# A change to a kernel

A Trainium2 kernel in raw Bass. Each change is traced through the code before it is run; then its result is given, and at the end why.

## The inputs

The reference program's inputs, by name, type and shape:

~~~text
x: float32 [64, 128, 128]
adj: float32 [64, 128, 128]
nodemask: bool [64, 128]
L0_gnn_W1: float32 [128, 128]
L0_gnn_b1: float32 [128]
L0_gnn_W2: float32 [128, 128]
L0_gnn_b2: float32 [128]
L0_gnn_eps: float32 [1]
L1_gnn_W: float32 [128, 256]
L1_gnn_b: float32 [128]
L2_gnn_weight: float32 [128, 128]
L2_gnn_bias: float32 [128]
L3_gnn_W1: float32 [256, 128]
L3_gnn_b1: float32 [128]
L3_gnn_W2: float32 [128, 128]
L3_gnn_b2: float32 [128]
L3_gnn_gamma: float32 [128]
L3_gnn_beta: float32 [128]
~~~

## The kernel

This version passes the check below. Parts that the changes do not touch are left out, as marked.

~~~python
import concourse.bass as bass
from concourse import mybir
from contextlib import ExitStack
from functools import partial
P = 128
B = 64
GROUP = 2
GROUPS = B // GROUP
SLOTS = 4
ROUNDS = GROUPS // SLOTS
PERIOD = 24.2
APART = PERIOD / SLOTS
AGES1 = 4
UNITS = GROUPS
PERIOD3 = 16.6
GW = GROUP * P
ELL = 4
CSR = 2
SLOT_W = ELL * P
CSR_W = CSR * P
# ... lines 21 to 30 left out
def gnn_stack(nc, x_d, a_d, at_d, mask_d, diag_d, front_d, back_d, eps_d, a_g, at_g, out_d):
# ... lines 32 to 41 left out
    with ctx:
        def sb(name, shape, dt=f32):
            return ctx.enter_context(nc.sbuf_tensor(name, shape, dt))
        def sem(name):
            return ctx.enter_context(nc.semaphore(name))
# ... lines 47 to 68 left out
        ident3 = sb("ident3", [P, ELL - 1, P], f32r)
        odd = sb("odd", [P, ELL - 1, P], bf16)
        place = sb("place", [P, ELL])
        listed_i = sb("listed_i", [P, CSR], i32)
        listed = sb("listed", [P, CSR])
# ... lines 74 to 87 left out
        bias3 = sb("bias3", [P, ELL, P], bf16)
# ... lines 89 to 106 left out
        std = [[sb(f"std{l}_{k}", [P, GROUP]) for k in K4] for l in range(3)]
# ... lines 108 to 124 left out
        fits = sb("fits", [P, GROUPS, GROUP * (ELL + CSR)])
# ... lines 126 to 132 left out
        TE = [sb(f"TE{q}", [P, GROUP, ELL - 1, P], f32r) for q in K2]
# ... lines 134 to 136 left out
        S = [sb(f"S{q}", [P, GROUP, CSR_W], f32r) for q in K2]
        T = [sb(f"T{q}", [P, GROUP, CSR_W], f32r) for q in K2]
        ST = [sb(f"ST{q}", [P, GROUP * CSR, P]) for q in K2]
        hE = [sb(f"hE{g}", [P, SLOT_W]) for g in K2]
        hC = sb("hC", [P, GROUP * CSR_W])
        sqE = [sb(f"sqE{g}", [P, ELL, P]) for g in K2]
        sqC = sb("sqC", [P, GROUP * CSR, P])
        unlike = [sb(f"unlike{q}", [P, GROUP, P], bf16) for q in K2]
        ROWS3 = 2 * ELL + GROUP * CSR
        ssum = [sb(f"ssum{q}", [P, ROWS3]) for q in K2]
        esd = [sb(f"esd{q}", [P, ROWS3]) for q in K2]
        erstd = [sb(f"erstd{q}", [P, ROWS3]) for q in K2]
        wE = [sb(f"wE{q}", [P, ROWS3]) for q in K2]
        ym = [sb(f"ym{q}", [P, GROUP, ELL, P]) for q in K2]
        yC = [sb(f"yC{q}", [P, GROUP * CSR, P]) for q in K2]
        half = sb("half", [P, GROUP, 2, P])
        accE = [sb(f"accE{q}", [P, GROUP, P]) for q in K2]
        tot = [sb(f"tot{q}", [P, GROUP, P]) for q in K2]
# ... lines 155 to 161 left out
        y4 = [sb(f"y4{q}", [P, GROUP, P]) for q in K2]
# ... lines 163 to 165 left out
        bank = [ctx.enter_context(nc.psum_tensor(f"bank{n}", [P, 512], f32)) for n in range(8)]
# ... lines 167 to 191 left out
        YC_ps = spans(bank[5])
# ... lines 193 to 208 left out
        aWS, ayn, ahT = ym[0][:, 0, 0:TILES, :], yC[0][:, 0:TILES, :], hE[0][:, 0:CH]
        assum, aesd, aerstd = ssum[0][:, 0:TILES], esd[0][:, 0:TILES], erstd[0][:, 0:TILES]
        aosb, agout, atout, ay4 = accE[0][:, 0, :], tot[0][:, 0, :], tout[0][:, 0, :], y4[0][:, 0, :]
        aA, aAT, rest, nz = (hC[:, i * P:(i + 1) * P] for i in range(4))
        rank, pos32, acc, goff = sqC[:, 0, :], sqC[:, 1, :], sqC[:, 2, :], orstd[1][:, 0:1]
        s_eps = sem("epsilon_loaded")
        s_fill = sem("vector_fills_done")
        s_front = sem("first_constants_loaded")
        s_const = sem("const_loaded")
        s_mask = sem("mask_loaded")
        s_diag = sem("diag_loaded")
        s_setp = sem("pool_setup_done")
        s_diff = sem("diagonal_of_diff")
        s_ident = sem("identities_placed")
        s_v = sem("vector_setup_steps")
        s_scaled = sem("scaled_identity_ready")
        s_bias = sem("biases_split")
        s_tables = sem("edge_tables_ready")
        s_center = sem("layer2_centered")
        x_loaded = [sem(f"x_loaded{k}") for k in K4]
        a_loaded = [sem(f"a_loaded{k}") for k in K4]
        at_loaded = [sem(f"at_loaded{k}") for k in K4]
        names = ["a0_ready", "ai_done", "ad_ready", "sums_psum", "sums_ready", "hole_found", "found_ready", "rdeg_ready", "rsq_ready", "dis0_done", "dis_ready",
                 "ot_ready", "unlike_done", "hT_psum", "hT_ready", "u_psum", "rT_ready", "y_psum",
                 "t0_done", "stats0", "var0", "std0", "rstd0", "x1_ready",
                 "xT_psum", "xT_ready", "p_psum", "p_ready", "q_psum", "z_done",
                 "t1_done", "stats1", "var1", "std1", "rstd1", "x2_ready",
                 "gT_psum", "gT_ready", "o_psum", "xb_ready",
                 "t2_done", "stats2", "var2", "std2", "rstd2", "mean1", "shift1", "x3_ready",
                 "x3T_psum", "x3T_ready", "hh_psum", "hh_ready", "res_ready"]
        s = {n: sem(n) for n in names}
        stored = [sem(f"group_stored{k}") for k in K4]
        ot_stored = [sem(f"ot_stored{k}") for k in K4]
        cnt_ready = sem("cnt_ready")
        count_psum = sem("count_psum")
        most_done = sem("most_done")
        off_ready = sem("off_ready")
        most_ready = sem("most_ready")
        got_loaded = [sem(f"got_loaded{q}") for q in K2]
        gh_loaded = [sem(f"gh_loaded{q}") for q in K2]
        gres_loaded = [sem(f"gres_loaded{q}") for q in K2]
        names3 = ["QT_psum", "TE_ready", "Qp_ready", "begun_ready", "S_psum", "S_ready", "V_psum", "T_ready", "ST_psum", "ST_ready",
                  "split_up", "split_done", "hs_ready", "HE0_psum", "HE1_psum", "HC_psum", "hE0_ready", "hE1_ready", "hC_ready",
                  "YE0_psum", "YE1_psum", "YC_psum", "sqE0_ready", "sqE1_ready", "sqC_ready", "ssE0_ready", "ssE1_ready", "ssC_ready",
                  "esd_ready", "erstd_ready", "wE_ready", "ymE0_ready", "ymE1_ready", "yC_ready", "O_psum", "half_done", "accE_ready",
# ... lines 254 to 259 stand in the diff
                  "ssum_ready", "sd_ready", "rstd_done", "yn_ready", "O_psum", "acc_done", "O_ready", "gamma_done", "t_done", "stats_done",
                  "var_ready", "ostd_ready", "orstd_done", "out_ready"]
        a = {n: b[m] for n, m in zip(anames, names3)}
        a["stored"] = sem("graph_stored")
        def after(engine, name, n):
            engine.wait_ge(a[name], UNITS + n)
        SLOT_STORED = ROUNDS * 2 * 16 + 1
        def staggered(stages, r, counts, ages):
            times = [(at + APART * k, i, k) for i, (at, _) in enumerate(stages) for k in K4]
            for at, i, k in sorted((at % PERIOD, i, k) for at, i, k in times):
                age = int((stages[i][0] + APART * k) // PERIOD)
                assert age < AGES1
                if age in ages:
                    stages[i][1](k, r - age, counts[age][k])
        def count(r):
            return [SLOTS * r + k + 1 for k in K4]
        def is_last(r):
            return isinstance(r, int) and r == ROUNDS - 1
        def rounds(engine, stages, once=(), counted=()):
            def all_counts(r):
                return [count(r - age) for age in range(AGES1)]
            plan = [(at, 0, i, 0, stage) for i, (at, stage) in enumerate(once)]
            for i, (at, stage) in enumerate(stages):
                for k in K4:
# ... lines 284 to 293 left out
        def wait_past(engine, semaphore, n):
            if not isinstance(n, int) or n > 0:
                engine.wait_ge(semaphore, n)
        T3 = {"idx": 0, "T": 2.44, "spu": 3.82, "hs": 6.51, "beg": 7.08, "Qp": 7.27, "rows": 8.02, "spl": 8.21, "kS": 11.23, "V": 11.89,
              "g0": 12.34, "T2": 14.04, "r0": 14.78, "cols": 15.16, "gc": 15.34, "kST": 15.55, "g1": 15.81, "rc": 16.63, "r1": 17.9,
              "m0": 18.3, "mc": 19.24, "s0": 19.26, "m1": 19.31, "sqc": 20.27, "d0": 20.97, "s1": 21.21, "dc": 21.5, "d1": 23.51,
              "std": 23.58, "rec": 24.31, "w": 25.33, "x0": 25.58, "yn": 25.84, "x1": 25.92, "a1": 28.54, "a2": 29.78, "sc": 31.11,
              "tot": 33.56, "gm": 33.91, "rs": 34.76, "st": 35.78, "ag": 37.68, "fstd": 38.76, "frec": 41.49, "om": 43.47, "sh": 46.57,
              "app": 49.01}
        AGES = 4
        START3, EARLY, CATCH, COUNTED = 216.0, 5.0, 25.0, 217.0
        def at_end(u):
            return isinstance(u, int) and u == UNITS - 1
# ... lines 307 to 329 left out
        def units(engine, stages, counted=()):
            last = UNITS // 2 - 1
# ... lines 332 to 346 left out
        def _(sp):
# ... lines 348 to 380 left out
                sp.dma_start(run(gOT[q][:, :, :]), ot_s[bass.ds(u, 1), :, :].rearrange("o p c -> p (o c)")).then_inc(got_loaded[q], 16)
            def load_h(u, q):
                sp.dma_start(run(gH[q][:, :, :]), hh_s[bass.ds(u, 1), :, :].rearrange("o p c -> p (o c)")).then_inc(gh_loaded[q], 16)
            def load_res(u, q):
                sp.dma_start(run(gRES[q][:, :, :]), res_s[bass.ds(u, 1), :, :].rearrange("o p c -> p (o c)")).then_inc(gres_loaded[q], 16)
            def first_units():
                for q in K2:
                    sp.wait_ge(ot_stored[q], 17)
                    load_ot(q, q)
                for q in K2:
                    sp.wait_ge(stored[q], 33)
                    load_h(q, q)
                    load_res(q, q)
            def next_ot(q, u, count):
                if not isinstance(u, int) or u < UNITS - 2:
                    sp.wait_ge(b["QT_psum"], count())
                    load_ot(u + 2, q)
            def next_h(q, u, count):
                if not isinstance(u, int) or u < UNITS - 2:
                    sp.wait_ge(b["split_done"], count())
                    sp.wait_ge(b["hs_ready"], count())
                    load_h(u + 2, q)
            def next_res(q, u, count):
                if not isinstance(u, int) or u < UNITS - 2:
# ... lines 405 to 411 stand in the diff
            edge_stages = [(T3["idx"] + 0.5, next_ot), (max(T3["spl"], T3["hs"]) + 1.5, next_h), (T3["rs"] + 0.8, next_res), (T3["app"] + 1.0, store)]
            rounds(sp, dense_stages)
            passage(dense_stages, edge_stages, once=[(ROUNDS // 2 * PERIOD + PERIOD * 3, first_units)])
            units(sp, edge_stages)
            for k in K4:
                sp.wait_ge(stored[k], SLOT_STORED)
                sp.wait_ge(ot_stored[k], ROUNDS * 16 + 1)
            sp.wait_ge(most_ready, 1)
            fullest = sp.value_load(most_i[0:1, 0:1], min_val=0, max_val=P * P)
            with sp.If(fullest > CAPACITY):
                for q in K2:
                    sp.wait_ge(out_stored[q], UNITS // 2 * 16 + 1)
                def load_adj(g):
                    sp.dma_start(aA[:, :], a_g[bass.ds(g, 1), :, :].rearrange("o p c -> p (o c)")).then_inc(a["A_loaded"], 16)
                load_adj(0)
                with sp.Fori(1, B) as g:
                    after(sp, "counted", g)
                    load_adj(g)
                after(sp, "counted", B)
                def graph(p, h, g):
                    load_adj(g)
                    sp.dma_start(gH[0][:, h, :], hh_s[bass.ds(p, 1), :, h * 2 * P:(h + 1) * 2 * P].rearrange("o p c -> p (o c)")).then_inc(a["in_loaded"], 16)
                    sp.dma_start(aAT[:, :], at_g[bass.ds(g, 1), :, :].rearrange("o p c -> p (o c)")).then_inc(a["in_loaded"], 16)
                    sp.dma_start(gRES[0][:, h, :], res_s[bass.ds(p, 1), :, h * P:(h + 1) * P].rearrange("o p c -> p (o c)")).then_inc(a["res_loaded"], 16)
                    after(sp, "out_ready", g + 1)
                    sp.dma_start(out_d[bass.ds(g, 1), :, :].rearrange("o p c -> p (o c)"), ay4).then_inc(a["stored"], 16)
                every_graph(sp, graph)
                sp.wait_ge(a["stored"], 16 * B + 1)
            for q in K2:
                sp.wait_ge(out_stored[q], UNITS // 2 * 16 + 1)
        @block.gpsimd
        def _(pool):
# ... lines 444 to 453 left out
            nc.gpsimd.iota(listed_i[:, :], pattern=[[P, CSR]], base=0, channel_multiplier=1)
# ... lines 455 to 475 left out
            def scale_adj(k, r, n):
                pool.wait_ge(s["ai_done"], n)
                pool.wait_ge(s["dis_ready"], n)
                nc.gpsimd.tensor_tensor(AD[k][:, :, :], AD[k][:, :, :], spread_cols(dis[:, k, :]), ALU.mult).then_inc(s["ad_ready"], 1)
# ... lines 480 to 494 left out
            def negate_mean(k, r, n):
                pool.wait_ge(s["var1"], n)
                wait_past(pool, s["shift1"], n - SLOTS)
                nc.gpsimd.tensor_tensor(mean1[k][:, :], mv[1][k][:, :, 0], minus[:, :], ALU.mult).then_inc(s["mean1"], 1)
            def make_shift(k, r, n):
# ... lines 500 to 502 left out
                nc.gpsimd.tensor_tensor(shift1[k][:, :], mean1[k][:, :], rstd[1][k][:, :], ALU.mult).then_inc(s["shift1"], 1)
            def add_bias2(k, r, n):
                if isinstance(r, int) and r == 0:
# ... lines 506 to 525 left out
            def add_halves(q, u, count):
                if at_end(u):
# ... lines 528 to 531 left out
            def add_pairs(q, u, count):
                if at_end(u):
# ... lines 534 to 537 left out
            def times_gamma(q, u, count):
                if at_end(u):
                    return
                pool.wait_ge(b["tot_ready"], count())
                nc.gpsimd.tensor_tensor(tot[q][:, :, :], tot[q][:, :, :], spread_rows(C["gamma"]), ALU.mult).then_inc(b["gout_done"], 1)
            def add_residual(q, u, count):
                if at_end(u):
# ... lines 545 to 547 left out
                wait_past(pool, b["out_ready"], count(2))
                nc.gpsimd.tensor_tensor(tout[q][:, :, :], tot[q][:, :, :], gRES[q][:, :, :], ALU.add).then_inc(b["tout_ready"], 1)
            def weights(q, u, count):
                if at_end(u):
                    return
                if isinstance(u, int) and u == 0:
# ... lines 554 to 557 left out
                wait_past(pool, b["yC_ready"], count(2))
                nc.gpsimd.tensor_tensor(wE[q][:, :], erstd[q][:, :], fits[:, bass.ds(u, 1), :].rearrange("p o d -> p (o d)"), ALU.mult).then_inc(b["wE_ready"], 1)
            def out_mean(q, u, count):
                pool.wait_ge(b["omv_ready"], count())
                wait_past(pool, b["oshift_ready"], count(2))
                nc.gpsimd.tensor_tensor(omean[q][:, :], omv[q][:, :, 0], minus[:, :], ALU.mult).then_inc(b["omean_ready"], 1)
            def out_shift(q, u, count):
                pool.wait_ge(b["omean_ready"], count())
                pool.wait_ge(b["orstd_done"], count())
                wait_past(pool, b["out_ready"], count(2))
                nc.gpsimd.tensor_tensor(oshift[q][:, :], omean[q][:, :], orstd[q][:, :], ALU.mult).then_inc(b["oshift_ready"], 1)
            dense_stages = [(3.9, add_scaled), (20.34, add_identity), (20.37, mark_edges), (26.78, find_holes), (28.51, keep_counts), (33.57, negate_mean),
                     (34.21, make_shift), (34.26, guard_root), (35.9, scale_adj), (37.09, add_bias2), (48.2, residual)]
            edge_stages = [(T3["spl"], split_lower), (T3["hs"], add_ends), (T3["a1"], add_halves), (T3["a2"], add_pairs), (T3["gm"], times_gamma),
                      (T3["rs"], add_residual), (T3["w"], weights), (T3["om"], out_mean), (T3["sh"], out_shift)]
# ... lines 573 to 577 left out
            with pool.If(fullest > CAPACITY):
                def graph(p, h, g):
# ... lines 580 to 591 left out
                    nc.gpsimd.tensor_tensor(agout, aosb, C["gamma"], ALU.mult).then_inc(a["gamma_done"], 1)
# ... lines 593 to 597 left out
        def _(act):
# ... lines 599 to 612 left out
            def ln_std(layer):
                def stage(k, r, n):
                    act.wait_ge(s[f"var{layer}"], n)
                    nc.scalar.activation(std[layer][k][:, :], mv[layer][k][:, :, 1], ACT.Sqrt, bias=eps_col[:, 0:1]).then_inc(s[f"std{layer}"], 1)
                return stage
            def evict(src, dst, wait, done, func=ACT.Copy, **kw):
# ... lines 619 to 626 left out
            def keep_sums(k, r, n):
# ... lines 628 to 631 left out
                nc.scalar.activation(sums[:, k, :, :], sums_ps, ACT.Copy).then_inc(s["sums_ready"], 1)
            def apply1(k, r, n):
                act.wait_ge(s["shift1"], n)
                for g in range(GROUP):
                    last = nc.scalar.activation(xn[1][k][:, g, :], t[1][k][:, g, :], ACT.Identity, bias=shift1[k][:, g:g + 1],
                                                scale=rstd[1][k][:, g:g + 1])
                last.then_inc(s["x2_ready"], 1)
            def apply2(k, r, n):
                act.wait_ge(s["rstd2"], n)
                for g in range(GROUP):
                    last = nc.scalar.activation(xn[2][k][:, g, :], t[2][k][:, g, :], ACT.Copy, scale=rstd[2][k][:, g:g + 1])
                last.then_inc(s["x3_ready"], 1)
            def keep_hh(k, r, n):
                act.wait_ge(stored[k], 32 * r + 1)
                act.wait_ge(s["hh_psum"], n)
                nc.scalar.activation(hh[k][:, :, :], hh_ps, ACT.Copy).then_inc(s["hh_ready"], 1)
# ... lines 648 to 650 left out
            def identities():
                nc.scalar.activation(ident3[:, :, :], ident[:, :].unsqueeze(1).to_broadcast([P, ELL - 1, P]), ACT.Copy).then_inc(s_ident, 1)
# ... lines 653 to 658 left out
            def split_upper(q, u, count):
# ... lines 660 to 662 left out
                nc.scalar.activation(gHu[q][:, :, :], gH[q][:, :, :], ACT.Copy).then_inc(b["split_up"], 1)
            def keep_Q(q, u, count):
                if isinstance(u, int) and u == 0:
# ... lines 666 to 671 left out
            def keep_S(q, u, count):
                act.wait_ge(b["S_psum"], count())
                wait_past(act, b["HC_psum"], count(2))
                nc.scalar.activation(S[q][:, :, :], SV_ps, ACT.Copy).then_inc(b["S_ready"], 1)
            def keep_ST(q, u, count):
                act.wait_ge(b["ST_psum"], count())
                wait_past(act, b["O_psum"], count(2))
                nc.scalar.activation(ST[q][:, :, :], ST_ps, ACT.Copy).then_inc(b["ST_ready"], 1)
            def hidden_ell(g):
                def stage(q, u, count):
                    act.wait_ge(b[f"HE{g}_psum"], count())
                    wait_past(act, b[f"YE{g}_psum"], count(1))
                    nc.scalar.activation(hE[g][:, :], HE_ps, ACT.Relu, bias=C["L3_b1"]).then_inc(b[f"hE{g}_ready"], 1)
                return stage
            def hidden_csr(q, u, count):
                act.wait_ge(b["HC_psum"], count())
                wait_past(act, b["YC_psum"], count(1))
                nc.scalar.activation(hC[:, :], run(HC_ps), ACT.Relu, bias=C["L3_b1"]).then_inc(b["hC_ready"], 1)
            def square_ell(g):
                def stage(q, u, count):
                    act.wait_ge(b[f"YE{g}_psum"], count())
                    wait_past(act, b[f"ssE{g}_ready"], count(1))
                    nc.scalar.activation(sqE[g][:, :, :], YE_ps[g], ACT.Square).then_inc(b[f"sqE{g}_ready"], 1)
                return stage
            def square_csr(q, u, count):
                act.wait_ge(b["YC_psum"], count())
                wait_past(act, b["ssC_ready"], count(1))
                nc.scalar.activation(sqC[:, :, :], YC_ps, ACT.Square).then_inc(b["sqC_ready"], 1)
            def spread(q, u, count):
                act.wait_ge(b["ssE0_ready"], count())
                act.wait_ge(b["ssE1_ready"], count())
# ... lines 703 to 727 stand in the diff
            act.wait_ge(most_ready, 1)
            fullest = act.value_load(most_i[0:1, 0:1], min_val=0, max_val=P * P)
            with act.If(fullest > CAPACITY):
                def graph(p, h, g):
                    with act.Fori(0, ALL_CHUNKS) as c:
                        n = g * ALL_CHUNKS + c + 1
                        after(act, "S_psum", n)
                        nc.scalar.activation(aS, aS_ps, ACT.Copy).then_inc(a["S_ready"], 1)
                        after(act, "ST_psum", n)
                        nc.scalar.activation(aST, aST_ps, ACT.Copy).then_inc(a["ST_ready"], 1)
                        after(act, "H_psum", n)
                        nc.scalar.activation(ahT, aH_ps, ACT.Relu, bias=C["L3_b1"]).then_inc(a["hT_ready"], 1)
                        after(act, "Y_psum", n)
                        nc.scalar.activation(asq, aY_ps, ACT.Square).then_inc(a["sq_ready"], 1)
                        after(act, "ssum_ready", n)
                        nc.scalar.activation(aesd, assum, ACT.Sqrt, bias=eps_col[:, 0:1], scale=invp).then_inc(a["sd_ready"], 1)
                        after(act, "rstd_done", n)
                        for i in range(TILES):
                            last = nc.scalar.activation(ayn[:, i, :], aY_ps[:, i, :], ACT.Copy, scale=aerstd[:, i:i + 1])
                        last.then_inc(a["yn_ready"], 1)
                    after(act, "var_ready", g + 1)
                    nc.scalar.activation(ostd[0][:, 0:1], omv[0][:, 0, 1:2], ACT.Sqrt, bias=eps_col[:, 0:1]).then_inc(a["ostd_ready"], 1)
                every_graph(act, graph)
        @block.vector
        def _(dve):
# ... lines 753 to 763 left out
            for i in range(ELL - 1):
                nc.vector.memset(odd[:, i, :], 2.0 * i + 1.0)
            for i in range(ELL):
                nc.vector.memset(place[:, i:i + 1], float(i))
            for i, counter in enumerate(stored + ot_stored + out_stored + [a["stored"]]):
# ... lines 769 to 774 left out
            nc.vector.tensor_scalar(scaled_id[:, :], ident[:, :], w2mean[:, 0:1], None, ALU.mult).then_inc(s_scaled, 1)
# ... lines 776 to 786 left out
            def edge_tables():
# ... lines 788 to 790 left out
                nc.vector.tensor_scalar(edge7[:, :], edge[:, 0:CSR_W], 2.0, 2.0 * ELL - 1.0, ALU.mult, ALU.add)
                nc.vector.scalar_tensor_tensor(tq[:, :], tri[:, :], 2.0, ident[:, :], ALU.mult, ALU.add).then_inc(s_tables, 1)
# ... lines 793 to 795 left out
            def center(row, matrix, row_out, matrix_out):
                nc.vector.tensor_reduce(b2mean[:, :], row, AX.X, ALU.add)
                then(nc.vector.tensor_reduce(w2mean[:, :], matrix, AX.X, ALU.add))
                nc.vector.tensor_scalar(b2mean[:, :], b2mean[:, :], invp, None, ALU.mult)
                then(nc.vector.tensor_scalar(w2mean[:, :], w2mean[:, :], invp, None, ALU.mult))
# ... lines 801 to 807 left out
            def split_layer3():
                split_bias(b2c[:, :], bias3, ELL, 4)
# ... lines 810 to 818 left out
            def layer_norm(layer):
# ... lines 820 to 830 left out
                def ln_rstd(k, r, n):
                    dve.wait_ge(s[f"std{layer}"], n)
                    nc.vector.reciprocal(rstd[layer][k][:, :], std[layer][k][:, :]).then_inc(s[f"rstd{layer}"], 1)
                def ln_apply(k, r, n):
                    dve.wait_ge(s[f"rstd{layer}"], n)
                    for g in range(GROUP):
                        last = nc.vector.tensor_scalar(xn[layer][k][:, g, :], t[layer][k][:, g, :], mv[layer][k][:, g, 0:1],
                                                       rstd[layer][k][:, g:g + 1], ALU.subtract, ALU.mult)
# ... lines 839 to 845 left out
            def sum0(k, r, n):
                dve.wait_ge(x_loaded[k], 16 * r + 16)
                dve.wait_ge(s["y_psum"], n)
                for g in range(GROUP):
                    last = nc.vector.scalar_tensor_tensor(t[0][k][:, g, :], y_ps[:, g, :], mask[:, bass.ds(GROUP * (SLOTS * r + k) + g, 1)],
                                                          X[k][:, g, :], ALU.mult, ALU.add)
# ... lines 852 to 859 left out
            def sum1a(k, r, n):
# ... lines 861 to 863 left out
                for g in range(GROUP):
                    last = nc.vector.scalar_tensor_tensor(z[k][:, g, :], q_ps[:, g, :], rdeg[:, k, g:g + 1],
                                                          own[k][:, g, :], ALU.mult, ALU.add)
# ... lines 867 to 870 left out
            def sum2(k, r, n):
# ... lines 872 to 874 left out
                for g in range(GROUP):
                    last = nc.vector.scalar_tensor_tensor(t[2][k][:, g, :], o_ps[:, g, :], dis[:, k, g:g + 1],
                                                          xb[k][:, g, :], ALU.mult, ALU.add)
# ... lines 878 to 881 left out
            def cast_counts():
# ... lines 883 to 885 left out
                nc.vector.tensor_scalar(cnt[:, :].rearrange("p (u g) -> p u g", g=GROUP), found[:, :, :], float(ELL), 0.0,
                                        ALU.subtract, ALU.max).then_inc(cnt_ready, 1)
                nc.vector.tensor_tensor(fits[:, :, 0:GROUP * ELL].rearrange("p u (g d) -> p u g d", g=GROUP),
                                        place[:, :].unsqueeze(1).unsqueeze(1).to_broadcast([P, GROUPS, GROUP, ELL]),
                                        found[:, :, :].unsqueeze(3).to_broadcast([P, GROUPS, GROUP, ELL]), ALU.is_lt)
            def fullest_graph():
                dve.wait_ge(count_psum, 1)
                nc.vector.tensor_copy(off[:, :], off_ps)
                nc.vector.tensor_scalar(off2[:, :], off_ps, 2.0, None, ALU.mult).then_inc(off_ready, 1)
                nc.vector.tensor_tensor(fits[:, :, GROUP * ELL:ROWS3].rearrange("p u (g c) -> p u g c", g=GROUP),
                                        listed[:, :].unsqueeze(1).unsqueeze(1).to_broadcast([P, GROUPS, GROUP, CSR]),
                                        graph_ps.rearrange("p (u g) -> p u g", g=GROUP).unsqueeze(3).to_broadcast([P, GROUPS, GROUP, CSR]), ALU.is_lt)
# ... lines 898 to 900 left out
                nc.vector.scalar_tensor_tensor(most[0:1, 0:1], most[0:1, 1:2], float(P * P), most[0:1, 0:1], ALU.mult, ALU.add).then_inc(most_done, 1)
                dve.wait_ge(most_done, 2)
                nc.vector.tensor_scalar(most_i[0:1, :], most[0:1, 0:1], float(P * P), 0.0, ALU.min, ALU.max).then_inc(most_ready, 1)
            def spread_last(ap, width=P):
                return ap.unsqueeze(2).to_broadcast([P, ap.shape[1], width])
            def begin(q, u, count):
                if isinstance(u, int) and u == 0:
                    dve.wait_ge(off_ready, 1)
                wait_past(dve, b["ST_psum"], count(2))
                for g in K2:
                    last = nc.vector.tensor_scalar(begun[q][:, g, :], edge[:, 0:CSR_W], off[:, bass.ds(u * GROUP + g, 1)], None, ALU.is_ge)
                last.then_inc(b["begun_ready"], 1)
            def slot_edges(q, u, count):
                dve.wait_ge(b["QT_psum"], count())
                wait_past(dve, b["HE1_psum"], count(2))
                nc.vector.tensor_tensor(TE[q][:, :, :, :], QT_ps.unsqueeze(2).to_broadcast([P, GROUP, ELL - 1, P]),
                                        odd[:, :, :].unsqueeze(1).to_broadcast([P, GROUP, ELL - 1, P]), ALU.is_equal).then_inc(b["TE_ready"], 1)
            def list_edges(q, u, count):
                dve.wait_ge(b["V_psum"], count())
                wait_past(dve, b["HC_psum"], count(2))
                nc.vector.tensor_tensor(T[q][:, :, :], SV_ps, edge7[:, :].unsqueeze(1).to_broadcast([P, GROUP, CSR_W]),
                                        ALU.is_equal).then_inc(b["T_ready"], 1)
            def sums_ell(g):
                def stage(q, u, count):
                    dve.wait_ge(b[f"sqE{g}_ready"], count())
                    wait_past(dve, b["esd_ready"], count(2))
                    nc.vector.tensor_reduce(ssum[q][:, g * ELL:(g + 1) * ELL], sqE[g][:, :, :], AX.X, ALU.add).then_inc(b[f"ssE{g}_ready"], 1)
                return stage
            def sums_csr(q, u, count):
                dve.wait_ge(b["sqC_ready"], count())
# ... lines 931 to 936 stand in the diff
                if at_end(u):
                    dve.wait_ge(b["erstd_ready"], count())
                    wait_past(dve, b["yC_ready"], count(2))
                    dve.wait_ge(b["wE_ready"], count(1))
                    nc.vector.tensor_tensor(wE[q][:, :], erstd[q][:, :], fits[:, u, :], ALU.mult).then_inc(b["wE_ready"], 1)
            def weigh_ell(g):
                def stage(q, u, count):
                    dve.wait_ge(b["wE_ready"], count())
                    wait_past(dve, b["half_done"], count(2))
                    nc.vector.tensor_tensor(ym[q][:, g, :, :], YE_ps[g], spread_last(wE[q][:, g * ELL:(g + 1) * ELL]), ALU.mult).then_inc(b[f"ymE{g}_ready"], 1)
                    if at_end(u) and g == 1:
                        last_ends(q, u, count)
                        total(q, u, count)
                        last_sums(q, u, count)
                return stage
# ... lines 952 to 958 stand in the diff
                dve.wait_ge(b["accE_ready"], count(1))
                nc.vector.tensor_tensor(half[:, :, :, :], ym[q][:, :, 0:2, :], ym[q][:, :, 2:4, :], ALU.add).then_inc(b["half_done"], 1)
                dve.wait_ge(b["half_done"], count())
                nc.vector.tensor_tensor(accE[q][:, :, :], half[:, :, 0, :], half[:, :, 1, :], ALU.add).then_inc(b["accE_ready"], 1)
            def last_sums(q, u, count):
                dve.wait_ge(b["tot_ready"], count())
                dve.wait_ge(b["tout_ready"], count(1))
                nc.vector.tensor_tensor(tot[q][:, :, :], tot[q][:, :, :], C["gamma"].unsqueeze(1).to_broadcast([P, GROUP, P]), ALU.mult).then_inc(b["gout_done"], 1)
                dve.wait_ge(b["gout_done"], count())
                dve.wait_ge(gres_loaded[q], (u - q) * 8 + 16)
                nc.vector.tensor_tensor(gRES[q][:, :, :], tot[q][:, :, :], gRES[q][:, :, :], ALU.add).then_inc(b["tout_ready"], 1)
            def total(q, u, count):
                dve.wait_ge(b["O_psum"], count())
                dve.wait_ge(b["accE_ready"], count())
                wait_past(dve, b["tout_ready"], count(2))
                nc.vector.tensor_tensor(tot[q][:, :, :], O_ps, accE[q][:, :, :], ALU.add).then_inc(b["tot_ready"], 1)
            def out_stats(q, u, count):
                dve.wait_ge(b["tout_ready"], count())
                for g in K2:
                    last = nc.vector.bn_stats(ostats[q][:, g, :], (gRES if at_end(u) else tout)[q][:, g, :])
                last.then_inc(b["ostats_done"], 1)
            def out_var(q, u, count):
                dve.wait_ge(s_const, 16)
                dve.wait_ge(b["ostats_done"], count())
                wait_past(dve, b["ostd_ready"], count(2))
                wait_past(dve, b["omean_ready"], count(2))
                for g in K2:
                    last = nc.vector.bn_aggr(omv[q][:, g, :], ostats[q][:, g, :])
                last.then_inc(b["omv_ready"], 1)
            def out_rstd(q, u, count):
                dve.wait_ge(b["ostd_ready"], count())
                wait_past(dve, b["out_ready"], count(2))
# ... lines 991 to 1003 stand in the diff
            def middle_var(q, u, count):
                if not at_end(u):
                    out_var(q, u, count)
                if isinstance(u, int) and u == UNITS - 2:
                    out_stats(q + 1, u + 1, lambda d=0: count(d - 1))
                    out_var(q + 1, u + 1, lambda d=0: count(d - 1))
            dense_stages = [(5.48, find_flaws), (14.94, sum0), (15.62, stats0), (16.57, var0), (19.4, rstd0), (20.43, apply0), (26.49, degrees), (27.21, sum1a),
                     (28.48, sum1b), (30.57, stats1), (31.6, inverse_root), (31.93, var1), (32.89, rstd1), (39.51, sum2),
# ... lines 1012 to 1018 stand in the diff
            dve.wait_ge(most_ready, 1)
            fullest = dve.value_load(most_i[0:1, 0:1], min_val=0, max_val=P * P)
            with dve.If(fullest > CAPACITY):
                dve.wait_ge(b["oshift_ready"], UNITS)
                nc.vector.tensor_scalar(edge1[:, :], edge[:, :], 1.0, None, ALU.add)
                def mark(n):
                    after(dve, "A_loaded", 16 * n)
                    nc.vector.tensor_scalar(nz[:, :], aA[:, :], 0.0, None, ALU.not_equal).then_inc(a["nz_done"], 1)
                    after(dve, "nz_done", n)
                with dve.Fori(0, B) as g:
                    mark(g + 1)
                    nc.vector.tensor_reduce(cntf[:, bass.ds(g, 1)], nz[:, :], AX.X, ALU.add).then_inc(a["counted"], 1)
                after(dve, "counted", B)
                nc.vector.tensor_copy(cnt[:, :], cntf[:, :]).then_inc(a["cnt_ready"], 1)
                after(dve, "off_psum", 1)
                nc.vector.tensor_copy(off[:, :], aoff_ps).then_inc(a["off_ready"], 1)
                after(dve, "off_ready", 1)
                def graph(p, h, g):
                    mark(g + (B + 1))
                    nc.vector.tensor_copy(goff[:, :], off[:, bass.ds(g, 1)])
                    nc.vector.memset(acc[:, :], 0.0)
                    nc.vector.tensor_tensor_scan(rank[:, :], nz[:, :], zeros[:, :], 0.0, ALU.add, ALU.add).then_inc(a["rank_done"], 1)
                    after(dve, "rank_done", g + 1)
                    nc.vector.scalar_tensor_tensor(pos32[:, :], rank[:, :], goff[:, 0:1], nz[:, :], ALU.add, ALU.mult).then_inc(a["shifted"], 1)
                    with dve.Fori(0, ALL_CHUNKS) as c:
# ... lines 1044 to 1053 left out
                        nc.vector.tensor_tensor(aWS, aM_ps, aST, ALU.mult).then_inc(a["WS_ready"], 1)
# ... lines 1055 to 1061 left out
                        after(dve, "O_psum", n)
# ... lines 1063 to 1074 left out
                    nc.vector.tensor_scalar(ay4, atout, omv[0][:, 0, 0:1], orstd[0][:, 0:1], ALU.subtract, ALU.mult).then_inc(a["out_ready"], 1)
                every_graph(dve, graph)
        @block.tensor
        def _(pe):
# ... lines 1079 to 1093 left out
            def mlp0a(k, r, n):
                if isinstance(r, int) and r == 0:
# ... lines 1096 to 1104 left out
            def mlp0b(k, r, n):
                if isinstance(r, int) and r == 0:
# ... lines 1107 to 1117 left out
            def project1(k, r, n):
                if isinstance(r, int) and r == 0:
# ... lines 1120 to 1131 left out
            def project2(k, r, n):
                if isinstance(r, int) and r == 0:
# ... lines 1134 to 1152 left out
            def indices(q, u, count):
                if isinstance(u, int) and u == 0:
# ... lines 1155 to 1162 left out
            def start_rows(q, u, count):
                if isinstance(u, int) and u == 0:
# ... lines 1165 to 1174 left out
            def start_columns(q, u, count):
                pe.wait_ge(b["T_ready"], count())
                for i in range(GROUP * CSR):
                    g, c = i // CSR, i % CSR
                    last = nc.tensor.matmul(ST_ps[:, i, :], begun[q][:, g, c * P:(c + 1) * P], diff[:, :], start=True, stop=True)
                last.then_inc(b["ST_psum"], 1)
            def gather_ell(g):
                def stage(q, u, count):
                    pe.wait_ge(b["split_done"], count())
                    pe.wait_ge(b["TE_ready"], count())
                    if isinstance(u, int) and u == 0:
# ... lines 1186 to 1198 left out
            def gather_csr(q, u, count):
                pe.wait_ge(b["split_done"], count())
                pe.wait_ge(b["T_ready"], count())
                if isinstance(u, int) and u == 0:
# ... lines 1203 to 1209 left out
                last.then_inc(b["HC_psum"], 1)
            def project(ps, hidden, tiles, done):
                nc.tensor.matmul(run(ps), ones_b[:, :], run(bias3[:, :, :]), start=True, stop=False)
                for i in range(tiles):
                    last = nc.tensor.matmul(ps[:, i, :], hidden[:, i * P:(i + 1) * P], w2c[:, :], start=False, stop=i == tiles - 1)
                last.then_inc(b[done], 1)
            def mlp_ell(g):
                def stage(q, u, count):
                    if isinstance(u, int) and u == 0:
                        pe.wait_ge(s["z_done"] if g == 0 else s["sums_ready"], GROUPS)
                        pe.wait_ge(s_bias, 3)
                        pe.wait_ge(most_done, 1)
                    pe.wait_ge(b[f"hE{g}_ready"], count())
                    wait_past(pe, b[f"ymE{g}_ready"], count(1))
                    project(YE_ps[g], hE[g], ELL, f"YE{g}_psum")
                return stage
            def mlp_csr(q, u, count):
                if isinstance(u, int) and u == 0:
                    pe.wait_ge(s["t2_done"], GROUPS)
                pe.wait_ge(b["hC_ready"], count())
                wait_past(pe, b["yC_ready"], count(1))
                project(YC_ps, hC, GROUP * CSR, "YC_psum")
            def scatter(q, u, count):
# ... lines 1233 to 1238 stand in the diff
                    for c in range(CSR):
                        last = nc.tensor.matmul(O_ps[:, g, :], ST[q][:, g * CSR + c, :], yC[q][:, g * CSR + c, :], start=c == 0, stop=c == CSR - 1)
                last.then_inc(b["O_psum"], 1)
            dense_stages = [(5.87, hidden0), (7.19, mlp0a), (12.19, mlp0b), (21.57, count_row), (22.18, turn1), (24.73, project1), (36.61, aggregate2),
                     (38.48, project2), (49.49, turn3), (54.26, project3)]
            edge_stages = [(T3["idx"], indices), (T3["rows"], start_rows), (T3["V"], place_rows), (T3["cols"], start_columns), (T3["g0"], gather_ell(0)),
                      (T3["g1"], gather_ell(1)), (T3["gc"], gather_csr), (T3["m0"], mlp_ell(0)), (T3["m1"], mlp_ell(1)), (T3["mc"], mlp_csr),
                      (T3["sc"], scatter)]
            rounds(pe, dense_stages)
            pe.wait_ge(s_ident, 1)
            passage(dense_stages, edge_stages, once=[(COUNTED + 0.8, count_graphs)])
            units(pe, edge_stages)
            pe.wait_ge(most_ready, 1)
            fullest = pe.value_load(most_i[0:1, 0:1], min_val=0, max_val=P * P)
            with pe.If(fullest > CAPACITY):
                after(pe, "cnt_ready", 1)
                nc.tensor.matmul(aoff_ps, tri[:, :], cnt[:, :], start=True, stop=True).then_inc(a["off_psum"], 1)
                def graph(p, h, g):
                    with pe.Fori(0, ALL_CHUNKS) as c:
                        n = g * ALL_CHUNKS + c + 1
                        after(pe, "begun_ready", n)
                        nc.tensor.matmul(aS_ps, diff[:, :], abegun, start=True, stop=True).then_inc(a["S_psum"], 1)
                        for i in range(TILES):
# ... lines 1262 to 1288 left out
                        last.then_inc(a["O_psum"], 1)
# ... lines 1290 to 1323 left out
~~~

## The check

Each version is built for the chip and then run in the instruction-level simulator with its race detector on. The run must end, and the outputs must be finite and agree with the reference within bounds. A version can fail by a data race, a semaphore race, a deadlock, NaN or inf, wrong values, a read of memory that it has not written, or a refusal by the build. The simulator fills memory that was never written with NaN and refuses most reads of bytes that still belong to an earlier tile.

## Change 1, to the kernel above

~~~diff
--- before.py
+++ after.py
@@ -254,6 +254,7 @@
                   "tot_ready", "gout_done", "tout_ready", "ostats_done", "omv_ready", "omean_ready", "ostd_ready", "orstd_done", "oshift_ready", "out_ready"]
         b = {n: sem("u_" + n) for n in names3}
         out_stored = [sem(f"out_stored{q}") for q in K2]
+        last_ready, yA_ready = sem("last_ready"), sem("yA_ready")
         anames = ["A_loaded", "nz_done", "counted", "cnt_ready", "off_psum", "off_ready", "in_loaded", "res_loaded", "split_up", "split_done",
                   "at_high", "at_rest", "at_middle", "at_split", "rank_done", "shifted", "pos_ready", "begun_ready", "S_psum", "S_ready",
                   "ST_psum", "ST_ready", "V_psum", "T_ready", "T16_ready", "H_psum", "hT_ready", "M_psum", "WS_ready", "Y_psum", "sq_ready",
@@ -405,7 +406,12 @@
                     sp.wait_ge(b["tout_ready"], count())
                     load_res(u + 2, q)
             def store(q, u, count):
-                sp.wait_ge(b["out_ready"], count())
+                if isinstance(u, int) and u == UNITS - 2:
+                    return
+                if at_end(u):
+                    sp.wait_ge(last_ready, 1)
+                else:
+                    sp.wait_ge(b["out_ready"], count())
                 sp.dma_start(out_d[bass.ds(u * GROUP, GROUP), :, :].rearrange("g p f -> p g f"), (gRES if at_end(u) else y4)[q][:, :, :]).then_inc(out_stored[q], 16)
             dense_stages = [(24.2, next_a), (25.28, next_x), (25.66, next_at), (26.27, keep(ot, ot_s, "ot_ready", ot_stored)),
                      (58.51, keep(res, res_s, "res_ready", stored)), (69.62, keep(hh, hh_s, "hh_ready", stored))]
@@ -703,25 +709,39 @@
                 act.wait_ge(b["ssC_ready"], count())
                 wait_past(act, b["erstd_ready"], count(2))
                 nc.scalar.activation(esd[q][:, :], ssum[q][:, :], ACT.Sqrt, bias=eps_col[:, 0:1], scale=invp).then_inc(b["esd_ready"], 1)
+                if at_end(u):
+                    act.wait_ge(b["wE_ready"], count())
+                    wait_past(act, b["O_psum"], count(2))
+                    for i in range(2, GROUP * CSR):
+                        last = nc.scalar.activation(yC[q][:, i, :], YC_ps[:, i, :], ACT.Copy, scale=wE[q][:, 2 * ELL + i:2 * ELL + i + 1])
+                    last.then_inc(yA_ready, 1)
             def out_std(q, u, count):
+                if isinstance(u, int) and u == UNITS - 2:
+                    apply_out(1 - q, u - 1, lambda d=0: count(d + 1))
                 act.wait_ge(b["omv_ready"], count())
                 wait_past(act, b["orstd_done"], count(2))
                 nc.scalar.activation(ostd[q][:, :], omv[q][:, :, 1], ACT.Sqrt, bias=eps_col[:, 0:1]).then_inc(b["ostd_ready"], 1)
+            def middle_apply(q, u, count):
+                if not (isinstance(u, int) and u in (UNITS - 3, UNITS - 1)):
+                    apply_out(q, u, count)
             def apply_out(q, u, count):
-                if at_end(u):
-                    return
                 act.wait_ge(b["oshift_ready"], count())
                 act.wait_ge(out_stored[q], (u - q) * 8 + 1)
                 for g in K2:
                     last = nc.scalar.activation(y4[q][:, g, :], tout[q][:, g, :], ACT.Identity, bias=oshift[q][:, g:g + 1],
                                                 scale=orstd[q][:, g:g + 1])
+                    if isinstance(u, int) and u == UNITS - 2 and g == 0:
+                        last.then_inc(b["out_ready"], 1)
                 last.then_inc(b["out_ready"], 1)
+                if isinstance(u, int) and u == UNITS - 2:
+                    act.wait_ge(b["out_ready"], UNITS)
+                    act.dma_start(out_d[u * GROUP:(u + 1) * GROUP, :, :].rearrange("g p f -> p g f"), y4[q][:, :, :]).then_inc(out_stored[q], 16)
             dense_stages = [(6.13, keep_hT), (9.59, relu_u), (18.14, ln_std(0)), (22.88, keep_xT), (25.51, keep_sums), (26.81, keep_p), (29.16, root_rowsum),
                      (32.43, ln_std(1)), (34.71, apply1), (37.63, keep_gT), (44.5, ln_std(2)), (46.32, apply2), (51.26, keep_x3T),
                      (54.46, keep_hh)]
             edge_stages = [(T3["spu"], split_upper), (T3["Qp"], keep_Q), (T3["kS"], keep_S), (T3["kST"], keep_ST), (T3["r0"], hidden_ell(0)),
                       (T3["r1"], hidden_ell(1)), (T3["rc"], hidden_csr), (T3["s0"], square_ell(0)), (T3["s1"], square_ell(1)),
-                      (T3["sqc"], square_csr), (T3["std"], spread), (T3["fstd"], out_std), (T3["app"], apply_out)]
+                      (T3["sqc"], square_csr), (T3["std"], spread), (T3["fstd"], out_std), (T3["app"], middle_apply)]
             rounds(act, dense_stages, once=[(PERIOD, identities)])
             passage(dense_stages, edge_stages)
             units(act, edge_stages)
@@ -931,6 +951,9 @@
                 wait_past(dve, b["esd_ready"], count(2))
                 nc.vector.tensor_reduce(ssum[q][:, 2 * ELL:ROWS3], sqC[:, :, :], AX.X, ALU.add).then_inc(b["ssC_ready"], 1)
             def invert(q, u, count):
+                if at_end(u):
+                    out_rstd(q, u - 2, lambda d=0: count(d + 2))
+                    total(1 - q, u - 1, lambda d=0: count(d + 1))
                 dve.wait_ge(b["esd_ready"], count())
                 wait_past(dve, b["wE_ready"], count(2))
                 nc.vector.reciprocal(erstd[q][:, :], esd[q][:, :]).then_inc(b["erstd_ready"], 1)
@@ -952,7 +975,8 @@
             def weigh_csr(q, u, count):
                 dve.wait_ge(b["wE_ready"], count())
                 wait_past(dve, b["O_psum"], count(2))
-                nc.vector.tensor_tensor(yC[q][:, :, :], YC_ps, spread_last(wE[q][:, 2 * ELL:ROWS3]), ALU.mult).then_inc(b["yC_ready"], 1)
+                n = 2 if at_end(u) else GROUP * CSR
+                nc.vector.tensor_tensor(yC[q][:, 0:n, :], YC_ps[:, 0:n, :], spread_last(wE[q][:, 2 * ELL:2 * ELL + n]), ALU.mult).then_inc(b["yC_ready"], 1)
             def last_ends(q, u, count):
                 dve.wait_ge(b["ymE0_ready"], count())
                 dve.wait_ge(b["ymE1_ready"], count())
@@ -991,13 +1015,15 @@
                 nc.vector.reciprocal(orstd[q][:, :], ostd[q][:, :]).then_inc(b["orstd_done"], 1)
                 if at_end(u):
                     dve.wait_ge(b["orstd_done"], count())
-                    dve.wait_ge(b["out_ready"], count(1))
                     for g in K2:
                         last = nc.vector.tensor_scalar(gRES[q][:, g, :], gRES[q][:, g, :], omv[q][:, g, 0:1], orstd[q][:, g:g + 1], ALU.subtract, ALU.mult)
-                    last.then_inc(b["out_ready"], 1)
+                    last.then_inc(last_ready, 1)
             def middle_total(q, u, count):
-                if not at_end(u):
+                if not (isinstance(u, int) and u >= UNITS - 2):
                     total(q, u, count)
+            def middle_rstd(q, u, count):
+                if not (isinstance(u, int) and u == UNITS - 3):
+                    out_rstd(q, u, count)
             def middle_stats(q, u, count):
                 if not at_end(u):
                     out_stats(q, u, count)
@@ -1012,7 +1038,7 @@
                      (41.27, stats2), (42.85, var2), (44.78, rstd2)]
             edge_stages = [(T3["beg"], begin), (T3["T"], slot_edges), (T3["T2"], list_edges), (T3["d0"], sums_ell(0)), (T3["d1"], sums_ell(1)), (T3["dc"], sums_csr),
                       (T3["rec"], invert), (T3["x0"], weigh_ell(0)), (T3["x1"], weigh_ell(1)), (T3["yn"], weigh_csr),
-                      (T3["tot"], middle_total), (T3["st"], middle_stats), (T3["ag"], middle_var), (T3["frec"], out_rstd)]
+                      (T3["tot"], middle_total), (T3["st"], middle_stats), (T3["ag"], middle_var), (T3["frec"], middle_rstd)]
             rounds(dve, dense_stages, once=[(21, split_layer1), (22, center_layer2), (26, center_layer3), (26.1, diagonal_flaws), (72, split_layer3)], counted=(1, 2, 3))
             passage(dense_stages, edge_stages, once=[(COUNTED, cast_counts), (COUNTED + 1.2, fullest_graph)])
             units(dve, edge_stages, counted=range(-8, 1))
@@ -1233,6 +1259,8 @@
                 if isinstance(u, int) and u == 0:
                     pe.wait_ge(s["hh_ready"], GROUPS)
                 pe.wait_ge(b["yC_ready"], count())
+                if at_end(u):
+                    pe.wait_ge(yA_ready, 1)
                 pe.wait_ge(b["ST_ready"], count())
                 wait_past(pe, b["tot_ready"], count(1))
                 for g in K2:
~~~

### Trace

1. The diff, hunk by hunk.
- New semaphores `last_ready` and `yA_ready`.
- SP `store`: skips u=30; u=31 waits `last_ready`.
- ACT `spread` at u=31: two more activations, `YC_ps[:, 2:4, :]` (`bank[5]`) into `yC[1][:, 2:4, :]`, scaled by `wE` columns 10 and 11, then `yA_ready`.
- ACT `out_std` at u=30: `apply_out` of 29 first. `middle_apply` skips 29 and 31. `apply_out` of 30 increments `out_ready` twice and starts the store DMA.
- DVE `invert` at u=31: `out_rstd` of 29 and `total` of 30 first.
- DVE `weigh_csr` at u=31: tiles 0 and 1 only.
- DVE `out_rstd` at u=31: loses its `out_ready` wait and increments `last_ready`.
- `middle_total` skips 30 and 31; `middle_rstd` skips 29.
- PE `scatter` at u=31: also waits `yA_ready`.

2. Are the argument shifts right? UNITS is 32 and q is the parity of u. `invert` at u=31, q=1, calls `out_rstd(1, 29, ...)` with count 30, and `total(0, 30, ...)` with count 31. `out_std` at u=30, q=0, calls `apply_out(1, 29, ...)` with count 30. Each skipped stage is replaced exactly once, so totals are unchanged.

3. `out_ready`: units 0 to 29 give 30, and unit 30 gives two more, 32 in all. ACT is the only remaining edge-phase incrementer, since DVE's became `last_ready`. `act.wait_ge(b["out_ready"], UNITS)` therefore needs both halves of `y4[0]` complete before the DMA reads them. The waits at count(2) ask for at most 30, met by unit 29 in ACT's order.

4. `out_stored[0]`: `apply_out` of 30 waits 30*8+1 = 241, which is the start value 1 plus fifteen SP stores of 16. All earlier stores have landed before ACT's DMA adds 16, giving 257, and SP's final wait is 16*16+1 = 257. The `out_stored[1]` end value is the same with stores 29 and 31 on SP. A DMA from ACT is legal, and its output slice 60:62 is the skipped one.

5. `last_ready`: one increment, on the second `tensor_scalar` over `gRES[1]`. Do both halves reach memory before the DMA? Both are on DVE, strict FIFO, and the store waits on the later one's completion. The removed `out_ready` wait guarded only the increment order; the result lives in `gRES[1]`, not `y4`, so no data wait goes with it.

6. Deadlock at the tail: `total` of 30 now sits in `invert` of 31, while `middle_stats` of 30 needs `tout_ready` 31, hence that total. By raw times stats 30 comes at 35.78 and invert 31 at 16.6+24.31 = 40.91, which would stall DVE.

7. That conclusion needs correction. By the same raw times, `middle_var` of 30 at 37.68 would run `out_stats` of 31 before x1 of 31 at 16.6+25.92 = 42.52, and the passing kernel would already hang. The tail is therefore reordered in `units`, whose body is left out. The margin by which stats 30 follows invert 31 cannot be fixed from the printed lines.

8. Given that order, is the chain free of a cycle? `out_rstd` of 29 waits `ostd_ready` 30, from the unmoved `out_std` of 29. Pool `out_shift` of 29 then gets `orstd_done` 30. `total` of 30 waits `O_psum` 31 and `accE_ready` 31; the former comes from scatter 30, and add_pairs 30 at 46.38 precedes out_shift 29 at 46.57 on Pool. Neither needs spread 31. ACT's new wait for `wE_ready` 32 is served by the end of `invert` 31, whose own `esd_ready` comes from the activation just before it. No cycle appears here.

9. New `yC` writes: DVE writes tiles 0:2 and ACT 2:4, disjoint. ACT waits `O_psum` count(2) = 30, so scatter 29 is done with `yC[1]`. Scatter 31 waits both `yC_ready` and `yA_ready`. `wE` columns 10 and 11 are written in full before `wE_ready` reaches 32, and the scale `[P, 1]` operand is legal.

10. `YC_ps` reads: `YC_ps = spans(bank[5])` is a single 2 KiB bank. ACT reads `YC_ps[:, i, :]` for i=2 and 3 after `act.wait_ge(b["wE_ready"], count())`. DVE reads `YC_ps[:, 0:n, :]` in `weigh_csr` after `dve.wait_ge(b["wE_ready"], count())`. What orders the two? `weigh_csr` also waits only `O_psum` count(2); it never waits `yA_ready`. ACT does not wait `yC_ready` 32. Neither engine waits for the other.

11. Does it matter that the columns are disjoint and both are reads? The Trainium skill's PSUM page says a ScalarE read with a VectorE read in one bank and quadrant raises `PSUM_COLLISION`, disjoint columns included, and readers can receive wrong data. Both operands cover all 128 partitions, so all four quadrants are shared. `weigh_ell(0)` on `YE_ps[0]` may delay DVE's read of bank 5, but a delay is not an order.

12. Was this pair ordered before? Previously ACT's edge stages read bank 5 only in `square_csr`, and DVE's read followed through `sqC_ready`, `ssC_ready`, `esd_ready` and `wE_ready`. The new ACT reads begin after that chain ends, so it no longer covers them. Whether the detector reports two reads in one bank is not shown; the listed check does count PSUM bank conflicts.

13. Weighing: counts, store order, `yC` halves and arguments close. The unseen tail order leaves a possible deadlock that the printed lines do not establish. The fault that the printed lines do show is the unordered ACT and DVE access to `bank[5]` at u=31. The forecast is a PSUM bank conflict, with a pass remaining possible if the detector ignores read pairs.

Verdict before the run: it fails with a data race (chance of passing: 42 in 100).

### Result

The version failed with a data race.

~~~text
PsumBankConflict: PSUM bank conflict (core 0): DVE READ(bank5) and the earlier Activation READ(bank5) both use PSUM bank 5, partitions 0-31, and nothing orders them: the earlier instruction is Activation instruction #994 and engine DVE is only synchronized with Activation instructions through #992.
Prior Instruction I-3693 : ACT Activation out=[dt.float32@yC1_set+384:[[512, 128], [1, 128]]] in=[dt.float32@bank5_set+384:[[512, 128], [1, 128]], 0, dt.float32@wE1_set+11:[[12, 128], [1, 1]], 0] func=ActivationFunctionType.Copy  update:S[yA_ready]++1
Current Instruction I-5906 : DVE TensorTensor wait:S[u_O_psum]>=30 out=[dt.float32@yC1_set:[[512, 128], [1, 256]]] in=[dt.float32@bank5_set:[[512, 128], [1, 256]], dt.float32@wE1_set+8:[[12, 128], [1, 2], [0, 128]]] op=AluOpType.mult  update:S[u_yC_ready]++1
~~~

## Trying a fix

Step 10 found this fault. The message's I-3693 is tile 3 of the new ACT loop in `spread`; I-5906 is `weigh_csr` with n = 2. DVE's wait must count `yA_ready`, whose single increment follows both ACT reads of bank 5.

~~~diff
--- before.py
+++ after.py
@@ -976,4 +976,6 @@
                 dve.wait_ge(b["wE_ready"], count())
                 wait_past(dve, b["O_psum"], count(2))
+                if at_end(u):
+                    dve.wait_ge(yA_ready, 1)
                 n = 2 if at_end(u) else GROUP * CSR
                 nc.vector.tensor_tensor(yC[q][:, 0:n, :], YC_ps[:, 0:n, :], spread_last(wE[q][:, 2 * ELL:2 * ELL + n]), ALU.mult).then_inc(b["yC_ready"], 1)
~~~

`yA_ready` reaches 1 after the second ACT read, so DVE's read follows both. ACT waits only for `wE_ready` 32, signalled in `invert` 31, and `O_psum` 30, from scatter 29; neither needs `weigh_csr` 31, so no cycle shows. Both waits ask for 1, leaving the counts intact. What remains is the left-out tail order in `units`, or another fault in the moved stages that the first one hid; a pass is likelier. Chance of passing: 83 in 100.

The patched version passed the check.

The run confirms that the added wait orders the two reads and that the build and its run end; it was not run on a chip. The patch cures the fault and gives up the overlap of the `yC` halves, while ACT still scales tiles 2 and 3. "DVE's wait must count `yA_ready`" is too strong: an ACT wait for `yC_ready` 32 before its reads could supply the order too, untried.

## Why change 1 failed

The deciding rule comes from the message and the Trainium skill's PSUM page: two engines' accesses to one bank and quadrant need an order, reads and disjoint columns included. In the earlier kernel, once `wE_ready` was signalled for a unit, only DVE still read that unit's values from the bank.

A chip would be harmed if the reads overlap (not run): that page measured ScalarE-read against VectorE-read raising `PSUM_COLLISION`, with mostly wrong data.

The trace in hindsight. The counts 241, 257, 32 and `wE` columns 10 and 11 recount correctly.

Step 6 is likely false: "invert 31 at 16.6+24.31 = 40.91". `last = UNITS // 2 - 1` and `AGES = 4` point to 16.6 per pair of units, so 8.3 per unit: 32.61, before stats 30 at 35.78. Step 7's "The tail is therefore reordered" falls with it: x1 of 31 is 34.22, before 37.68. Step 8's "46.38" becomes 38.08; its order still holds. The body of `units` is left out, so this reading of steps 6 to 8 is likely, not certain.

Step 12's "the listed check does count PSUM bank conflicts" is false as read from the page: the check's list names data races but no bank conflicts. The result settles that the detector reports read pairs, as a data race. The patched version keeps the moved `total` and ends, so the suspected deadlock does not occur there.

To carry over. When part of a PSUM evacuation moves to a second engine, check that the two engines' reads of one bank and 32-partition quadrant are ordered, directly or through a chain of waits, even where both only read disjoint columns; a common releasing semaphore does not order them against each other.
